# A scratch tensor and a stream shuffle at the head of the vector program of the feed-forward pass that prepares the weights

A Trainium2 kernel in raw Bass, reviewed for correctness before it was run.

## The reference

~~~python
import numpy as np
import jax
import jax.numpy as jnp
def _softmax(x, axis=-1):
    return jax.nn.softmax(x, axis=axis)
def _gelu(x):
    return jax.nn.gelu(x, approximate=True)
def _silu(x):
    return jax.nn.silu(x)
def _sigmoid(x):
    return jax.nn.sigmoid(x)
def _layernorm(x, axis=-1, eps=1e-05):
    m = jnp.mean(x, axis=axis, keepdims=True)
    v = jnp.var(x, axis=axis, keepdims=True)
    return (x - m) / jnp.sqrt(v + eps)
def _scatter_add(tgt, idx, src, axis=0):
    return tgt.at[idx].add(src)
def _segment_sum(src, seg, n):
    return jax.ops.segment_sum(src, seg, n)
kernel_name = 'mk_macaron_d1_jaxref_r4_6227c6'
def setup_inputs(seed: int=0):
    np.random.seed(seed)
    _w = jnp.asarray
    def _L0_attn_setup():
        import jax, jax.numpy as jnp
        import numpy as np
        LAMBDA_0 = 1.0
        EPS = 1e-06
        key = jax.random.key(seed)
        ks = jax.random.split(key, 5)
        B, T, D, H = (4, 512, 256, 128)
        x = jax.random.normal(ks[0], (B, T, D), dtype=jnp.float32)
        Wq = jax.random.normal(ks[1], (H, D), dtype=jnp.float32) * D ** (-0.5)
        Wk = jax.random.normal(ks[2], (H, D), dtype=jnp.float32) * D ** (-0.5)
        Wv = jax.random.normal(ks[3], (H, D), dtype=jnp.float32) * D ** (-0.5)
        Wo = jax.random.normal(ks[4], (D, H), dtype=jnp.float32) * H ** (-0.5)
        bq = jnp.zeros((H,), jnp.float32)
        bk = jnp.zeros((H,), jnp.float32)
        bv = jnp.zeros((H,), jnp.float32)
        bo = jnp.zeros((D,), jnp.float32)
        return {'x': x, 'Wq': Wq, 'bq': bq, 'Wk': Wk, 'bk': bk, 'Wv': Wv, 'bv': bv, 'Wo': Wo, 'bo': bo}
    _L0_attn_in = _L0_attn_setup()
    def _L0_ffn_setup():
        import jax, jax.numpy as jnp
        import numpy as np
        EMB = 256
        FF = 4 * EMB
        def _ternary(w):
            scale = jnp.maximum(jnp.mean(jnp.abs(w)), 1e-08)
            w_t = jnp.clip(jnp.round(w / scale), -1.0, 1.0)
            return w + jax.lax.stop_gradient(w_t - w)
        key = jax.random.key(seed)
        kx, k1, k2, kb1, kb2 = jax.random.split(key, 5)
        x = jax.random.normal(kx, (4, 512, EMB), dtype=jnp.float32)
        lim1 = 1.0 / np.sqrt(EMB)
        lim2 = 1.0 / np.sqrt(FF)
        W1 = jax.random.uniform(k1, (FF, EMB), jnp.float32, -lim1, lim1)
        b1 = jax.random.uniform(kb1, (FF,), jnp.float32, -lim1, lim1)
        W2 = jax.random.uniform(k2, (EMB, FF), jnp.float32, -lim2, lim2)
        b2 = jax.random.uniform(kb2, (EMB,), jnp.float32, -lim2, lim2)
        return {'x': x, 'W1': W1, 'b1': b1, 'W2': W2, 'b2': b2}
    _L0_ffn_in = _L0_ffn_setup()
    _d = {'L0_attn_x': _L0_attn_in['x'], 'L0_attn_Wq': _L0_attn_in['Wq'], 'L0_attn_bq': _L0_attn_in['bq'], 'L0_attn_Wk': _L0_attn_in['Wk'], 'L0_attn_bk': _L0_attn_in['bk'], 'L0_attn_Wv': _L0_attn_in['Wv'], 'L0_attn_bv': _L0_attn_in['bv'], 'L0_attn_Wo': _L0_attn_in['Wo'], 'L0_attn_bo': _L0_attn_in['bo'], 'L0_ffn_W1': _L0_ffn_in['W1'], 'L0_ffn_b1': _L0_ffn_in['b1'], 'L0_ffn_W2': _L0_ffn_in['W2'], 'L0_ffn_b2': _L0_ffn_in['b2']}
    _x0 = _d['L0_attn_x']
    _d['L0_attn_x'] = jax.random.normal(jax.random.fold_in(jax.random.key(seed), 1), (8, 1024, 256), dtype=_x0.dtype)
    del _x0
    return _d
def reference(L0_attn_x, L0_attn_Wq, L0_attn_bq, L0_attn_Wk, L0_attn_bk, L0_attn_Wv, L0_attn_bv, L0_attn_Wo, L0_attn_bo, L0_ffn_W1, L0_ffn_b1, L0_ffn_W2, L0_ffn_b2):
    def _L0_attn_ref(x, Wq, bq, Wk, bk, Wv, bv, Wo, bo):
        import jax, jax.numpy as jnp
        import numpy as np
        LAMBDA_0 = 1.0
        EPS = 1e-06
        B, T, D = x.shape
        H = Wq.shape[0]
        Q = jnp.einsum('btd,hd->bth', x, Wq) + bq
        K = jnp.einsum('btd,hd->bth', x, Wk) + bk
        V = jnp.einsum('btd,hd->bth', x, Wv) + bv
        A0 = jnp.broadcast_to(jnp.eye(H, dtype=jnp.float32) / LAMBDA_0, (B, H, H))
        M0 = jnp.zeros((B, H, H), jnp.float32)
        def step(carry, qkv):
            A, M = carry
            q, k, v = qkv
            s_t = jnp.sum(k * q, axis=-1, keepdims=True)
            u = k / (jnp.linalg.norm(k, axis=-1, keepdims=True) + EPS)
            Au = jnp.einsum('bij,bj->bi', A, u)
            denom = 1.0 + jnp.sum(u * Au, axis=-1, keepdims=True)
            A = A - jnp.einsum('bi,bj->bij', Au, Au) / denom[..., None]
            z = Au / denom
            alpha = s_t * z
            M = M + jnp.einsum('bi,bj->bij', v, alpha)
            o = jnp.einsum('bij,bj->bi', M, q)
            return ((A, M), o)
        qkv = (jnp.swapaxes(Q, 0, 1), jnp.swapaxes(K, 0, 1), jnp.swapaxes(V, 0, 1))
        _, O = jax.lax.scan(step, (A0, M0), qkv)
        O = jnp.swapaxes(O, 0, 1)
        return jnp.einsum('bth,dh->btd', O, Wo) + bo
    def _L0_ffn_ref(x, W1, b1, W2, b2):
        import jax, jax.numpy as jnp
        import numpy as np
        EMB = 256
        FF = 4 * EMB
        def _ternary(w):
            scale = jnp.maximum(jnp.mean(jnp.abs(w)), 1e-08)
            w_t = jnp.clip(jnp.round(w / scale), -1.0, 1.0)
            return w + jax.lax.stop_gradient(w_t - w)
        h = jnp.einsum('bsd,fd->bsf', x, _ternary(W1)) + b1
        h = jax.nn.gelu(h, approximate=False)
        out = jnp.einsum('bsf,df->bsd', h, _ternary(W2)) + b2
        return out
    x = L0_attn_x
    x = x + 0.5 * _L0_ffn_ref(_layernorm(x, axis=-1), L0_ffn_W1, L0_ffn_b1, L0_ffn_W2, L0_ffn_b2)
    x = x + _L0_attn_ref(_layernorm(x, axis=-1), L0_attn_Wq, L0_attn_bq, L0_attn_Wk, L0_attn_bk, L0_attn_Wv, L0_attn_bv, L0_attn_Wo, L0_attn_bo)
    x = x + 0.5 * _L0_ffn_ref(_layernorm(x, axis=-1), L0_ffn_W1, L0_ffn_b1, L0_ffn_W2, L0_ffn_b2)
    return x
_drawn_inputs = setup_inputs
def setup_inputs(seed=0):
    import zlib
    import numpy as np
    out = dict(_drawn_inputs(seed))
    spreads = {'L0_attn_bq': (0.0, 0.1),
     'L0_attn_bk': (0.0, 0.1),
     'L0_attn_bv': (0.0, 0.1),
     'L0_attn_bo': (0.0, 2.0)}
    factors = {'L0_ffn_b1': 8.0, 'L0_ffn_b2': 200.0}
    for name, (base, spread) in spreads.items():
        noise = np.random.default_rng([zlib.crc32(name.encode()), seed]).standard_normal(out[name].shape)
        drawn = base * np.exp(spread * noise) if base else spread * noise
        out[name] = jnp.asarray(drawn.astype(out[name].dtype))
    for name, factor in factors.items():
        out[name] = (out[name] * factor).astype(out[name].dtype)
    return out
~~~

## The kernel before

This version passed the check below.

Parts that the change does not touch are left out, as marked.

~~~python
from contextlib import ExitStack
import concourse.bass as bass
from concourse import mybir
F32 = mybir.dt.float32
F16 = mybir.dt.float16
ALU = mybir.AluOpType
ACT = mybir.ActivationFunctionType
AX_X = mybir.AxisListType.X
P = 128
BATCH, T, D = 8, 1024, 256
H = 128
FF = 1024
DC = D // P
FC = FF // P
TOKENS = BATCH * T
BLOCK = 512
BT = BLOCK // P
NBLOCK = TOKENS // BLOCK
CHUNKS = T // P
NP = BATCH * CHUNKS
GROUP = 4
NG = NP // GROUP
HC = CHUNKS // 2
NSTEP = 2 * BATCH
LN_EPS = 1e-5
NORM_EPS = 1e-6
W = 32
RW = W // 2
NW = P // W
def wait(eng, sem, value):
    if not isinstance(value, int) or value > 0:
        eng.wait_ge(sem, value)
class Step:
    def __init__(self, pair, parity):
        self.pair, self.s, self.n = pair, parity, pair * 2 + parity
    def later(self, k):
        p = self.s + k
        return Step(self.pair + p // 2, p % 2)
def steps(eng, count, body, head=3, tail=1):
    for n in range(head):
        body(Step(n // 2, n % 2))
    with eng.Fori(head // 2, (count - tail) // 2) as m:
        body(Step(m, 1))
        body(Step(m + 1, 0))
    for n in range(count - tail, count):
        body(Step(n // 2, n % 2))
def is_first(st):
    return isinstance(st.n, int) and st.n == 0
def is_last(st, count):
    return isinstance(st.n, int) and st.n == count - 1
def constants(nc, ctx, c):
    def sb(name, shape, dt=F32):
        return ctx.enter_context(nc.sbuf_tensor(name, shape, dt))
    c.w1 = sb("w1_ternary", [P, DC, FF], F16)
    c.w2 = sb("w2_ternary", [P, FC, D], F16)
    c.b1 = sb("b1_columns", [P, FC])
    c.hb2 = sb("half_b2_rows", [P, D])
    c.ident = sb("ident", [P, P])
    c.ident16 = sb("ident16", [P, P], F16)
    c.causal = sb("causal", [P, P])
    c.minus_half = sb("minus_half", [P, BT])
    c.eps = sb("ln_eps", [P, BT])
    c.plus_half = sb("plus_half", [P, BT])
    c.R = [sb(f"lane_rows{i}", [P, W, 2 * W]) for i in range(2)]
    c.lane_ident = sb("lane_ident", [P, RW, W])
class Preparation:
    def __init__(self, nc, ctx, a, c, ps):
        def tmp(name, shape, dt=F32):
            return ctx.enter_context(nc.sbuf_tensor(name, shape, dt))
        def sem(name):
            return ctx.enter_context(nc.semaphore(name))
        self.nc, self.a, self.c = nc, a, c
        self.raw = [tmp("w1_raw", [P, DC * FF]), tmp("w2_raw", [P, FC * D])]
        self.tern = [c.w1[:].rearrange("p c f -> p (c f)"), c.w2[:].rearrange("p c d -> p (c d)")]
        self.absw = tmp("abs_w", [P, 2, 2048])
        self.part = tmp("partial_sums", [P, 2, 32])
        self.colsum = tmp("column_sums", [P, 2])
        self.mean_w = tmp("mean_weights", [P, P])
        self.thr = tmp("thresholds", [P, 2, 2])
        self.below = tmp("below", [P, 2, 2048])
        self.b2_rows = tmp("b2_rows", [P, D])
        self.ps = ps
        self.w_in = [sem("prep_w1_in"), sem("prep_w2_in")]
        self.small_in = sem("prep_small_in")
        self.abs_done = sem("prep_abs_done")
        self.dve = sem("prep_dve_chain")
        self.links = 0
        self.sums_done = sem("prep_sums_done")
        self.mean_done = sem("prep_mean_done")
        self.pool = sem("prep_pool_chain")
        self.consts_done = sem("prep_constants_done")
        self.hb2_done = sem("prep_half_b2_done")
        self.ready = [sem("prep_w1_ready"), sem("prep_w2_ready")]
    def load(self, sp, i):
        view = self.a["W2T" if i else "W1T"].rearrange("(c p) f -> p c f", p=P)
        sp.dma_start(self.raw[i][:].rearrange("p (c f) -> p c f", c=FC if i else DC), view
                     ).then_inc(self.w_in[i], 16)
    def load_small(self, sp):
        sp.dma_start(self.c.b1[:], self.a["b1"]).then_inc(self.small_in, 16)
        sp.dma_start(self.b2_rows[:], self.a["b2"].partition_broadcast(P)).then_inc(self.small_in, 16)
    def absolute(self, act):
        nc = self.nc
        for i in range(2):
            act.wait_ge(self.w_in[i], 16)
            for half in (slice(0, 1024), slice(1024, 2048)):
                nc.scalar.activation(self.absw[:, i, half], self.raw[i][:, half], ACT.Abs).then_inc(self.abs_done, 1)
        act.wait_ge(self.small_in, 32)
        nc.scalar.mul(self.c.hb2[:], self.b2_rows[:], 0.5).then_inc(self.hb2_done, 1)
    def link(self, v, ins):
        self.links += 1
        ins.then_inc(self.dve, 1)
        v.wait_ge(self.dve, self.links)
    def sums(self, v, i):
        nc = self.nc
        for h in range(2):
            v.wait_ge(self.abs_done, 2 * i + h + 1)
            ins = nc.vector.tensor_reduce(
                self.part[:, i, 16 * h:16 * h + 16],
                self.absw[:, i, 1024 * h:1024 * h + 1024].rearrange("p (a b) -> p a b", b=64), AX_X, ALU.add)
        self.link(v, ins)
        nc.vector.tensor_reduce(self.colsum[:, i:i + 1], self.part[:, i], AX_X, ALU.add).then_inc(self.sums_done, 1)
    def mean(self, pe, i):
        pe.wait_ge(self.consts_done, 1)
        pe.wait_ge(self.sums_done, i + 1)
        self.nc.tensor.matmul(self.ps[i], self.mean_w[:], self.colsum[:, i:i + 1], start=True, stop=True
                              ).then_inc(self.mean_done, 1)
    def threshold(self, v, i):
        nc, thr = self.nc, self.thr
        v.wait_ge(self.mean_done, i + 1)
        self.link(v, nc.vector.tensor_scalar(thr[:, 0, i:i + 1], self.ps[i], 1e-8, 0.5, ALU.max, ALU.mult))
        self.link(v, nc.vector.tensor_scalar(thr[:, 1, i:i + 1], thr[:, 0, i:i + 1], -1.0, None, ALU.mult))
    def compare(self, v, i):
        self.link(v, self.nc.vector.tensor_scalar(self.below[:, i], self.raw[i][:], self.thr[:, 1, i:i + 1], None,
                                                  ALU.is_lt))
    def ternary(self, v, i):
        nc, thr = self.nc, self.thr
        nc.vector.scalar_tensor_tensor(out=self.tern[i], in0=self.raw[i][:], scalar=thr[:, 0, i:i + 1],
                                       in1=self.below[:, i], op0=ALU.is_gt, op1=ALU.subtract
                                       ).then_inc(self.ready[i], 1)
    def constants(self, pool):
        nc, c = self.nc, self.c
        nc.gpsimd.memset(c.minus_half[:], -0.5)
        nc.gpsimd.memset(c.eps[:], LN_EPS)
        nc.gpsimd.memset(c.plus_half[:], 0.5)
        nc.gpsimd.memset(self.mean_w[:], 1.0 / (FF * D))
        nc.gpsimd.memset(c.ident[:], 0.0)
        nc.gpsimd.memset(c.causal[:], 1.0).then_inc(self.pool, 1)
        pool.wait_ge(self.pool, 1)
        nc.gpsimd.affine_select(out=c.ident[:], in_=c.ident[:], compare_op=ALU.not_equal, fill=1.0,
                                base=0, pattern=[[1, P]], channel_multiplier=-1)
        nc.gpsimd.affine_select(out=c.causal[:], in_=c.causal[:], compare_op=ALU.is_ge, fill=0.0,
                                base=0, pattern=[[1, P]], channel_multiplier=-1).then_inc(self.pool, 1)
        pool.wait_ge(self.pool, 2)
        nc.gpsimd.tensor_copy(c.ident16[:], c.ident[:]).then_inc(self.consts_done, 1)
        pool.wait_ge(self.consts_done, 1)
    def leaf_constants(self, pool):
        nc, c = self.nc, self.c
        nc.gpsimd.memset(c.lane_ident[:], 0.0)
        for i in range(2):
            nc.gpsimd.memset(c.R[i][:], 0.0).then_inc(self.pool, 1)
        pool.wait_ge(self.pool, 4)
        for h in range(2):
            half = c.lane_ident[h * NP:(h + 1) * NP]
            nc.gpsimd.affine_select(out=half, in_=half, compare_op=ALU.not_equal, fill=1.0, base=h,
                                    pattern=[[2, RW], [-1, W]], channel_multiplier=0).then_inc(self.pool, 1)
        pool.wait_ge(self.pool, 6)
def feed_forward(nc, name, src, dst, c, a=None):
    x_v = src.rearrange("(n p t) d -> n p t d", p=P, t=BT)
    o_v = dst.rearrange("(n p t) d -> n p t d", p=P, t=BT)
    with ExitStack() as ctx:
        def sb(what, shape, dt=F32):
            return ctx.enter_context(nc.sbuf_tensor(f"{name}_{what}", shape, dt))
        def psum(what, shape, dt=F32):
            return ctx.enter_context(nc.psum_tensor(f"{name}_{what}", shape, dt))
        def sem(what):
            return ctx.enter_context(nc.semaphore(f"{name}_{what}"))
        x = [sb(f"x{s}", [P, BT, D]) for s in range(2)]
        bn = sb("bn", [P, BT, 6])
        gate = sb("gate", [P, 1])
        mv = sb("mean_var", [P, BT, 2])
        ve = sb("var_eps", [P, BT])
        rstd = sb("rstd", [P, BT])
        xn = sb("xn", [P, BT, D])
        xh = sb("xn_high", [P, BT, D], F16)
        xl = sb("xn_rest", [P, BT, D], F16)
        xTh = [sb(f"xT_high{s}", [P, BT, DC, P], F16) for s in range(2)]
        xTl = [sb(f"xT_rest{s}", [P, BT, DC, P], F16) for s in range(2)]
        hh = [sb(f"h_high{s}", [P, FC, BLOCK], F16) for s in range(2)]
        hl = [sb(f"h_rest{s}", [P, FC, BLOCK], F16) for s in range(2)]
        xb = [sb(f"x_plus_bias{s}", [P, BT, D]) for s in range(2)]
        xo = [sb(f"x_out{s}", [P, BT, D]) for s in range(2)]
        ps_h = [psum(f"ps_h{i}", [P, BLOCK]) for i in range(4)]
        ps_y = [psum(f"ps_y{i}", [P, D]) for i in range(2)]
        x_in = [sem(f"x_in{s}") for s in range(2)]
        bn_done = sem("bn_done")
        stats_done = sem("stats_done")
        ve_done = sem("ve_done")
        rstd_done = sem("rstd_done")
        xn_done = sem("xn_done")
        xh_done = sem("xh_done")
        xl_done = sem("xl_done")
        xb_done = sem("xb_done")
        turned = [sem(f"turned{s}") for s in range(2)]
        h_done = sem("h_done")
        g_done = sem("g_done")
        hl_done = sem("hl_done")
        y_done = sem("y_done")
        xo_done = sem("xo_done")
        stored = [sem(f"stored{s}") for s in range(2)]
        prep = Preparation(nc, ctx, a, c, [y[:, 0:1] for y in ps_y]) if a is not None else None
        def crossed(eng, st):
            if not is_first(st):
                before = st.later(-1)
                eng.wait_ge(turned[before.s], 32 * (before.pair + 1))
        def two_ahead(st):
            return not isinstance(st.n, int) or st.n + 2 < NBLOCK
        def run(eng, step):
            steps(eng, NBLOCK, step, tail=3)
        with nc.Block() as block:
            @block.sync
            def _(sp):
                def load(st):
                    if not (isinstance(st.n, int) and st.n < 2):
                        wait(sp, xn_done, st.n - 1)
                        wait(sp, xb_done, st.n - 1)
                    sp.dma_start(x[st.s][:], x_v[st.n]).then_inc(x_in[st.s], 16)
                def turn(st):
                    sp.wait_ge(xh_done, st.n + 1)
                    if not is_first(st):
                        wait(sp, h_done, FC * (st.n - 1))
                    sp.dma_start_transpose(xTh[st.s][:].rearrange("p t d x -> p (t d) x"),
                                           xh[:].rearrange("p t d -> p (t d)")).then_inc(turned[st.s], 16)
                    sp.wait_ge(xl_done, st.n + 1)
                    sp.dma_start_transpose(xTl[st.s][:].rearrange("p t d x -> p (t d) x"),
                                           xl[:].rearrange("p t d -> p (t d)")).then_inc(turned[st.s], 16)
                def step(st):
                    if not is_last(st, NBLOCK):
                        turn(st.later(1))
                    if two_ahead(st):
                        load(st.later(2))
                load(Step(0, 0))
                if prep:
                    prep.load(sp, 0)
                    prep.load(sp, 1)
                    prep.load_small(sp)
                load(Step(0, 1))
                turn(Step(0, 0))
                for n in range(NBLOCK):
                    step(Step(n // 2, n % 2))
            @block.vector
            def _(v):
                def stats(st):
                    v.wait_ge(x_in[st.s], 16 * (st.pair + 1))
                    for t in range(BT):
                        i = nc.vector.bn_stats(bn[:, t], x[st.s][:, t])
                    i.then_inc(bn_done, 1)
                    v.wait_ge(bn_done, st.n + 1)
                    wait(v, rstd_done, st.n)
                    nc.vector.memset(gate[:], 0.0)
                    for t in range(BT):
                        i = nc.vector.bn_aggr(mv[:, t], bn[:, t])
                    i.then_inc(stats_done, 1)
                def normalise(st):
                    v.wait_ge(rstd_done, st.n + 1)
                    wait(v, xh_done, st.n)
                    wait(v, xl_done, st.n)
                    for t in range(BT):
                        i = nc.vector.tensor_scalar(xn[:, t], x[st.s][:, t], mv[:, t, 0:1], rstd[:, t:t + 1],
                                                    ALU.subtract, ALU.mult)
                    i.then_inc(xn_done, 1)
                def rest(st, f):
                    v.wait_ge(g_done, FC * st.n + f + 1)
                    if f == 0:
                        wait(v, y_done, BT * (st.n - 1)) if not is_first(st) else None
                    nc.vector.tensor_tensor(hl[st.s][:, f], ps_h[f % 4][:], hh[st.s][:, f],
                                            ALU.subtract).then_inc(hl_done, 1)
                def finish(st, t):
                    v.wait_ge(y_done, BT * st.n + t + 1)
                    if t == 0:
                        v.wait_ge(xb_done, st.n + 1)
                        wait(v, stored[st.s], st.pair * 16)
                    nc.vector.scalar_tensor_tensor(out=xo[st.s][:, t], in0=ps_y[t % 2][:], scalar=0.5,
                                                   in1=xb[st.s][:, t], op0=ALU.mult, op1=ALU.add
                                                   ).then_inc(xo_done, 1)
                def step(st):
                    first, last, prev = is_first(st), is_last(st, NBLOCK), st.later(-1)
                    if not last:
                        normalise(st.later(1))
                    for f in range(FC):
                        rest(st, f)
                        if not first and f in (2, 4, 6):
                            finish(prev, (f - 2) // 2)
                        if first and prep:
                            if f == 1:
                                prep.threshold(v, 1)
                            elif f == 4:
                                prep.compare(v, 1)
                            elif f == 6:
                                prep.ternary(v, 1)
                        if f == 6 and two_ahead(st):
                            stats(st.later(2))
                    if not first:
                        finish(prev, BT - 1)
                stats(Step(0, 0))
                if prep:
                    prep.sums(v, 0)
                normalise(Step(0, 0))
                if prep:
                    prep.threshold(v, 0)
                    prep.compare(v, 0)
                    prep.ternary(v, 0)
                    prep.sums(v, 1)
                stats(Step(0, 1))
                run(v, step)
                for t in range(BT):
                    finish(Step((NBLOCK - 1) // 2, (NBLOCK - 1) % 2), t)
            @block.gpsimd
            def _(pool):
                def rsqrt(st):
                    pool.wait_ge(stats_done, st.n + 1)
                    nc.gpsimd.tensor_tensor(ve[:], mv[:, :, 1], c.eps[:], ALU.add).then_inc(ve_done, 1)
                    pool.wait_ge(ve_done, st.n + 1)
                    wait(pool, xn_done, st.n)
                    nc.gpsimd.tensor_tensor(rstd[:], ve[:], c.minus_half[:], ALU.pow).then_inc(rstd_done, 1)
                def split(st):
                    pool.wait_ge(xh_done, st.n + 1)
                    crossed(pool, st)
                    nc.gpsimd.tensor_tensor(xl[:], xn[:], xh[:], ALU.subtract).then_inc(xl_done, 1)
                def add_bias(st):
                    pool.wait_ge(x_in[st.s], 16 * (st.pair + 1))
                    wait(pool, xo_done, BT * (st.n - 1)) if not is_first(st) else None
                    nc.gpsimd.tensor_tensor(xb[st.s][:], x[st.s][:],
                                            c.hb2[:].unsqueeze(1).to_broadcast([P, BT, D]),
                                            ALU.add).then_inc(xb_done, 1)
                def step(st):
                    if not is_last(st, NBLOCK):
                        split(st.later(1))
                    add_bias(st)
                    if two_ahead(st):
                        rsqrt(st.later(2))
                if prep:
                    prep.constants(pool)
                rsqrt(Step(0, 0))
                split(Step(0, 0))
                if prep:
                    pool.wait_ge(xl_done, 1)
                    prep.leaf_constants(pool)
                    pool.wait_ge(prep.hb2_done, 1)
                rsqrt(Step(0, 1))
                run(pool, step)
            @block.scalar
            def _(act):
                def high(st):
                    act.wait_ge(xn_done, st.n + 1)
                    crossed(act, st)
                    nc.scalar.activation(xh[:], xn[:], ACT.Copy).then_inc(xh_done, 1)
                def gelu(st, f):
                    act.wait_ge(h_done, FC * st.n + f + 1)
                    if f == 0:
                        wait(act, y_done, BT * (st.n - 1)) if not is_first(st) else None
                    nc.scalar.activation(hh[st.s][:, f], ps_h[f % 4][:], ACT.Gelu, bias=c.b1[:, f:f + 1])
                    nc.scalar.activation(ps_h[f % 4][:], ps_h[f % 4][:], ACT.Gelu,
                                         bias=c.b1[:, f:f + 1]).then_inc(g_done, 1)
                def store(st):
                    wait(act, xo_done, BT * (st.n + 1))
                    act.dma_start(o_v[st.n], xo[st.s][:]).then_inc(stored[st.s], 16)
                def step(st):
                    late = st.later(-2)
                    for f in range(FC):
                        gelu(st, f)
                        if f == 2 and not (isinstance(st.n, int) and st.n < 2):
                            store(late)
                        if f == 0 and not is_last(st, NBLOCK):
                            high(st.later(1))
                if prep:
                    prep.absolute(act)
                high(Step(0, 0))
                run(act, step)
                store(Step(NBLOCK // 2 - 1, 0))
                store(Step(NBLOCK // 2 - 1, 1))
                for s in range(2):
                    act.wait_ge(stored[s], 16 * NBLOCK // 2)
            @block.tensor
            def _(pe):
                def first_product(st, f):
                    if f == 0:
                        pe.wait_ge(turned[st.s], 32 * (st.pair + 1))
                    if not (is_first(st) and f < 4):
                        pe.wait_ge(hl_done, FC * st.n + f - 3)
                    k = 0
                    for d in range(DC):
                        for part in (xTh, xTl):
                            ins = nc.tensor.matmul(ps_h[f % 4][:], c.w1[:, d, f * P:(f + 1) * P], part[st.s][:, :, d],
                                                   start=(k == 0), stop=(k == 2 * DC - 1))
                            k += 1
                    ins.then_inc(h_done, 1)
                def second_product(st, t, half):
                    if t == 0 and half == 0:
                        pe.wait_ge(hl_done, FC * (st.n + 1))
                        if prep and is_first(st):
                            pe.wait_ge(prep.ready[1], 1)
                    if half == 0 and not (is_first(st) and t < 2):
                        pe.wait_ge(xo_done, BT * st.n + t - 1)
                    for f in range(half * FC // 2, (half + 1) * FC // 2):
                        for part in (hh, hl):
                            ins = nc.tensor.matmul(ps_y[t % 2][:], part[st.s][:, f, t * P:(t + 1) * P], c.w2[:, f],
                                                   start=(f == 0 and part is hh), stop=(f == FC - 1 and part is hl))
                    if half:
                        ins.then_inc(y_done, 1)
                def step(st):
                    first, last, prev = is_first(st), is_last(st, NBLOCK), st.later(-1)
                    for f in range(FC):
                        first_product(st, f)
                        if not first and f > 0:
                            second_product(prev, (f - 1) // 2, (f - 1) % 2)
                    if not first:
                        second_product(prev, BT - 1, 1)
                if prep:
                    prep.mean(pe, 0)
                if prep:
                    prep.mean(pe, 1)
                    pe.wait_ge(prep.ready[0], 1)
                run(pe, step)
                for t in range(BT):
                    for half in range(2):
                        second_product(Step((NBLOCK - 1) // 2, (NBLOCK - 1) % 2), t, half)
def keys(nc, x1, m, c, a):
    x_v = x1.rearrange("(n c t) d -> n t c d", c=HC, t=P)
    uT_v = m.uT.rearrange("(c b) i j -> b i c j", b=BATCH)
    with ExitStack() as ctx:
        def sb(what, shape, dt=F32):
            return ctx.enter_context(nc.sbuf_tensor(f"keys_{what}", shape, dt))
        def psum(what, shape, dt=F32):
            return ctx.enter_context(nc.psum_tensor(f"keys_{what}", shape, dt))
        def sem(what):
            return ctx.enter_context(nc.semaphore(f"keys_{what}"))
        w = sb("wk", [P, DC, H])
        bias = sb("bk", [P, H])
        x = [sb(f"x{s}", [P, HC, D]) for s in range(2)]
        bn = sb("bn", [P, HC, 6])
        gate, no_sum = sb("gate", [P, 1]), sb("no_sum", [P, 1])
        mv = sb("mean_var", [P, HC, 2])
        ve = sb("var_eps", [P, HC])
        rstd = sb("rstd", [P, HC])
        xn = sb("xn", [P, HC, D])
        aT = [sb(f"aT{s}", [P, HC, DC, P]) for s in range(2)]
        k = [sb(f"k{s}", [P, HC, H]) for s in range(2)]
        junk = sb("junk", [P, HC, H])
        ksq = sb("k_squared", [P, HC])
        norm = sb("k_norm", [P, HC])
        norm_eps = sb("k_norm_eps", [P, HC])
        rnorm = sb("k_norm_inverse", [P, HC])
        u = [sb(f"u{s}", [P, HC, H]) for s in range(2)]
        uT = [sb(f"uT{s}", [P, HC, P]) for s in range(2)]
        ps_a = psum("ps_a", [P, HC, DC, P])
        ps_k = [psum(f"ps_k{s}", [P, HC, H]) for s in range(2)]
        ps_u = psum("ps_u", [P, HC, P])
        ps_p = [psum(f"ps_p{s}", [P, HC, P]) for s in range(2)]
        w_in = sem("w_in")
        x_in = [sem(f"x_in{s}") for s in range(2)]
        kk_start = sem("kk_start")
        bn_done = sem("bn_done")
        stats_done = sem("stats_done")
        ve_done = sem("ve_done")
        rstd_done = sem("rstd_done")
        xn_done = sem("xn_done")
        ta_done = sem("ta_done")
        aT_done = sem("aT_done")
        product_done = sem("k_product")
        k_done = sem("k_done")
        ksq_done = sem("ksq_done")
        norm_done = sem("norm_done")
        norm_eps_done = sem("norm_eps_done")
        rnorm_done = sem("rnorm_done")
        u_done = sem("u_done")
        tu_done = sem("tu_done")
        uT_done = sem("uT_done")
        p_done = sem("p_done")
        kk_done = sem("kk_done")
        aT_stored = [sem(f"aT_stored{s}") for s in range(2)]
        uT_stored = [sem(f"uT_stored{s}") for s in range(2)]
        def stage(st, lag, what):
            at = st.later(lag)
            if not isinstance(at.n, int) or 0 <= at.n < NSTEP:
                what(at)
        def run(eng, step, tail=4):
            steps(eng, NSTEP + 3, step, head=5, tail=tail)
        with nc.Block() as block:
            @block.sync
            def _(sp):
                def load(st):
                    if not (isinstance(st.n, int) and st.n < 2):
                        wait(sp, xn_done, st.n - 1)
                    sp.dma_start(x[st.s][:], x_v[st.n]).then_inc(x_in[st.s], 16)
                def store_a(st):
                    sp.wait_ge(aT_done, 2 * (st.n + 1))
                    sp.dma_start(m.aT[st.n], aT[st.s][:]).then_inc(aT_stored[st.s], 16)
                def store_u(st):
                    sp.wait_ge(uT_done, st.n + 1)
                    sp.dma_start(uT_v[st.pair, :, HC * st.s:HC * st.s + HC], uT[st.s][:]
                                 ).then_inc(uT_stored[st.s], 16)
                def step(st):
                    stage(st, 2, load)
                    stage(st, -1, store_a)
# ... lines 505 to 671 left out
LEAF_IN, LEAF_OUT, TURN_N, SCHUR, FIRST, ROWS, COLUMNS, QV, DOTS = (
# ... lines 673 to 685 left out
QV_MAX = 6
BANKS = 4
# ... lines 688 to 711 left out
def factorise(nc, name, end, m, c, a=None):
# ... lines 713 to 715 left out
    with ExitStack() as ctx:
        def sb(what, shape, dt=F32):
            return ctx.enter_context(nc.sbuf_tensor(f"{name}_{what}", shape, dt))
        def psum(what, shape, dt=F32):
            return ctx.enter_context(nc.psum_tensor(f"{name}_{what}", shape, dt))
        def sem(what):
            return ctx.enter_context(nc.semaphore(f"{name}_{what}"))
# ... lines 723 to 725 left out
        Y = [sb(f"Y{i}", [P, 512]) for i in range(2)]
# ... lines 727 to 738 left out
        YV = {w: sb(f"Yd_and_V{w}", [P, NP, w]) for w in (32, 64)}
        ps_lane = psum("ps_lane", [P, 2, 512])
        M = ps_lane[:].rearrange("p a (b x) -> p (a b) x", x=2 * W)
# ... lines 742 to 773 left out
        with nc.Block() as block:
# ... lines 775 to 836 left out
            def _(v):
# ... lines 838 to 842 left out
                def leaf(index, o):
                    r = leaf_number(o)
                    R = c.R[r % 2]
# ... lines 846 to 1096 left out
def gram(nc, m, c):
    uT_v, UA_v = (y.rearrange("(g k) i j -> g i k j", k=GROUP) for y in (m.uT, m.UA))
    with ExitStack() as ctx:
        def sb(what, shape, dt=F32):
            return ctx.enter_context(nc.sbuf_tensor(f"gram_{what}", shape, dt))
        def psum(what):
            return [ctx.enter_context(nc.psum_tensor(f"gram_{what}{i}", [P, GROUP, P], F32)) for i in range(2)]
        def sem(what):
            return ctx.enter_context(nc.semaphore(f"gram_{what}"))
# ... lines 1106 to 1227 left out
def outputs(nc, x1, x2, m, c, a):
    x_v, o_v = (y.rearrange("(b c t) d -> c t b d", b=BATCH, t=P) for y in (x1, x2))
    UA_v, qT_v, v_v = (y.rearrange("(g k) i j -> g i k j", k=GROUP) for y in (m.UA, m.qT, m.v))
    with ExitStack() as ctx:
        def sb(what, shape, dt=F32):
            return ctx.enter_context(nc.sbuf_tensor(f"out_{what}", shape, dt))
        def psum(what, shape):
            return ctx.enter_context(nc.psum_tensor(f"out_{what}", shape, F32))
        def sem(what):
            return ctx.enter_context(nc.semaphore(f"out_{what}"))
# ... lines 1238 to 1424 left out
def macaron(nc, a, out):
    def dram(name, shape):
        return nc.dram_tensor(name, shape, F32, kind="Internal").ap()
# ... lines 1428 to 1431 left out
    with ExitStack() as ctx:
# ... lines 1433 to 1435 left out
        with ExitStack() as own:
            m.KK, m.Tn, m.Tt = (own.enter_context(nc.sbuf_tensor(n, [P, NP, P], F32)) for n in ("KK", "Tn", "Tt"))
            m.dinv, m.ndinv = (own.enter_context(nc.sbuf_tensor(n, [P, NP], F32)) for n in ("dinv", "minus_dinv"))
            m.knorm, m.uq = (own.enter_context(nc.sbuf_tensor(n, [P, NP], F32)) for n in ("k_norms", "u_dot_q"))
# ... lines 1440 to 1445 left out
def kernel(**inputs):
# ... lines 1447 to 1464 left out
    for k, v in laid.items():
        arrays[f"in_{k}"] = np.ascontiguousarray(v)
        aps[k] = nc.dram_tensor(f"in_{k}", v.shape, _mybir.dt.from_np(v.dtype), kind="ExternalInput").ap()
    out = nc.dram_tensor("out_x", (TOKENS, D), F32, kind="ExternalOutput").ap()
# ... lines 1469 to 1472 left out
~~~

## The change

The change gives the feed-forward pass a small scratch tensor, `gate2`, of 32 fp32 columns on all 128 partitions. In the pass that also prepares the ternary weights, the Vector engine starts with a stream shuffle over that tensor in place. Its mask repeats the first sixteen rows of each group of 32 partitions over the other sixteen. Nothing consumes the result, so the arithmetic of the network stays as it was and the shuffle runs ahead of the first block's statistics.

~~~diff
--- before.py
+++ after.py
@@ -176,8 +176,9 @@
             return ctx.enter_context(nc.semaphore(f"{name}_{what}"))
         x = [sb(f"x{s}", [P, BT, D]) for s in range(2)]
         bn = sb("bn", [P, BT, 6])
         gate = sb("gate", [P, 1])
+        gate2 = sb("gate2", [P, 32])
         mv = sb("mean_var", [P, BT, 2])
         ve = sb("var_eps", [P, BT])
         rstd = sb("rstd", [P, BT])
         xn = sb("xn", [P, BT, D])
@@ -300,8 +301,10 @@
                         if f == 6 and two_ahead(st):
                             stats(st.later(2))
                     if not first:
                         finish(prev, BT - 1)
+                if prep:
+                    nc.vector.stream_shuffle(gate2[:], gate2[:], [16 * 0 + i % 16 for i in range(32)])
                 stats(Step(0, 0))
                 if prep:
                     prep.sums(v, 0)
                 normalise(Step(0, 0))
~~~

## The check

The check is the build for the chip, then a run in the instruction-level simulator with its race detector on. The run must end, and the outputs must be finite and agree with the reference within bounds. The ways it can end:

A. it passes
B. a data race: two accesses to the same memory (SBUF, PSUM or DRAM) that nothing orders, a PSUM bank conflict among them
C. a semaphore race: a wait that different increments can meet, or an increment or clear that is not ordered with a wait and can change what the wait sees
D. deadlock or hang: instructions wait on each other for ever, whether the build finds the cycle, the simulator stops, or the run times out
E. NaN or inf turns up in an output or on the way
F. wrong values: finite, but they differ from the reference by more than the check allows
G. a read of memory that was never written or still holds another tile's data, or an access out of bounds
H. the build refuses the kernel: no space, an operand or instruction that the hardware rules do not allow, or a check of the builder such as low-precision accumulation
I. the chip stops the program with an error

## The review, before the run

The change adds one allocation and one instruction, so the review asks what that instruction reads, what it writes, what orders it, and whether it fits and builds.

**Contents of `gate2`.** The tensor is made by `gate2 = sb("gate2", [P, 32])`, and `sb` only reserves space. The one other line that names it is `nc.vector.stream_shuffle(gate2[:], gate2[:], [16 * 0 + i % 16 for i in range(32)])`. It is both source and destination there, so its first access is a read.

No memset, DMA or copy fills it beforehand. The neighbouring `gate` differs: its only visible use in this function is `nc.vector.memset(gate[:], 0.0)`, which is a write.

**Could the bytes have been written earlier under another name?** The shuffle runs only under `if prep:`, in the pass that builds the weights. `constants` only allocates. Its memsets are issued by `prep.constants(pool)` and `prep.leaf_constants(pool)` inside this same block, into other live tensors.

The shuffle precedes `stats(Step(0, 0))`, so it is the Vector engine's first instruction in the block. The loads in flight then fill `x[0]`, `x[1]`, `raw`, `b1` and `b2_rows`, none of which overlaps `gate2`.

All 128 × 32 fp32 words are therefore untouched, and the simulator holds NaN there. The mask picks source rows 0 to 15 of each quadrant, all unwritten as well. The instruction reads never-written memory and would write NaN back.

**Does it matter that the result is dead?** No later line reads `gate2`, so no NaN can reach `out_x`, and the final comparison alone would not notice. The risk is the simulator's treatment of the operand when the shuffle executes. If it objects to an unwritten source, the run stops at the first Vector instruction. If it only tests the result for finiteness, it stops there with a NaN. If it does neither, the kernel passes.

**Ordering and races.** Only the Vector engine touches `gate2`, once, so no other instruction in the block conflicts. When the space is reused after the block, the case is the same as for `gate`. Safe.

**Semaphores.** The shuffle carries no `then_inc` and has no wait before it. `prep.dve` and `self.links` are unchanged, because `link` is not called. `bn_done`, `stats_done`, `rstd_done` and the `x_in` counts are as before. No new wait exists that could block. Safe.

**SBUF space.** `gate2` costs 128 bytes per partition. The constants take about 29 KB, with `lane_rows` the largest at 16 KB. The feed-forward tensors take about 74 KB and the preparation tensors about 51 KB, which makes roughly 154 KB. The Trainium skill's SBUF page puts usable space on trn2 at about 208 KiB per partition. Safe, and the second pass needs less.

**Legality.** Source and destination have the same shape, dtype and start partition, so swapped argument order would make no difference. The mask has 32 entries, all from 0 to 15. The Trainium skill's GPSIMD page says the Vector engine's stream shuffle permutes and broadcasts, so repeated entries are plausible. The operand covers whole quadrants. The in-place form and the builder's signature cannot be confirmed from the text, so a small build risk remains.

**PSUM, numerics, other engines.** No PSUM bank, matmul flag, activation or DMA changes. A short extra instruction only delays `stats(Step(0, 0))`, which is gated by semaphores.

**Least trusted place.** The source operand `gate2[:]` of the shuffle has no writer anywhere. A memset of `gate2` before it, with a semaphore wait between the two, would close the question.

Chances: A 0.16, B 0.01, C 0.01, D 0.01, E 0.21, F 0.01, G 0.49, H 0.09, I 0.01.

Forecast: G

## The result

The version read memory that it had not written, or went out of bounds.

~~~text
RuntimeError: Attempt to read data for sbuf tensor ffn1_gate2 (id: 23) accessed memory that's uninitialized
~~~

## The repair

A later version passed the same check. Against the failing version:

~~~diff
--- before.py
+++ after.py
@@ -297,19 +297,19 @@
                             elif f == 4:
                                 prep.compare(v, 1)
                             elif f == 6:
                                 prep.ternary(v, 1)
                         if f == 6 and two_ahead(st):
                             stats(st.later(2))
                     if not first:
                         finish(prev, BT - 1)
                 if prep:
-                    nc.vector.stream_shuffle(gate2[:], gate2[:], [16 * 0 + i % 16 for i in range(32)])
+                    v.wait_ge(prep.consts_done, 1); nc.vector.stream_shuffle(gate2[:], c.ident[:, 0:32], [16 * 0 + i % 16 for i in range(32)])
                 stats(Step(0, 0))
                 if prep:
                     prep.sums(v, 0)
                 normalise(Step(0, 0))
                 if prep:
                     prep.threshold(v, 0)
                     prep.compare(v, 0)
                     prep.ternary(v, 0)
                     prep.sums(v, 1)
~~~

## Why

**The fault.** The change allocates a scratch tensor with `gate2 = sb("gate2", [P, 32])`, which reserves space and writes nothing. Its only other mention in `feed_forward` is `nc.vector.stream_shuffle(gate2[:], gate2[:], [16 * 0 + i % 16 for i in range(32)])`. That one instruction uses the tensor as destination and as source, so the first access to the bytes is a read.

**Order of events.**

1. The vector program of the preparing pass begins at the line under `if prep:`, ahead of `stats(Step(0, 0))`. Nothing comes before the shuffle in that program, and it has no wait.
2. The other engines' programs in this block do not name `gate2`. The loads fill `x`, `raw`, `b1` and `b2_rows`, and the Pool engine fills the constants.
3. The shuffle fetches its source and finds bytes that nothing has written. The simulator stops with `Attempt to read data for sbuf tensor ffn1_gate2 (id: 23) accessed memory that's uninitialized`.

The message does not name the instruction. It names the tensor, and only one instruction in the printed function reads that tensor. The prefix `ffn1_` fits `f"{name}_{what}"`.

That nothing reads the result does not help. The check is on the read of the operand, not on any use of what comes out.

**The repair.** One line changes, and it does two things.

- The source becomes `c.ident[:, 0:32]`. That tensor is written whole by `nc.gpsimd.memset(c.ident[:], 0.0)` and then by the first `affine_select`. This removes the uninitialised read. `gate2` stays as destination and is still never written beforehand, and that version passes. So the unwritten destination was not the trouble, only the unwritten source.
- `v.wait_ge(prep.consts_done, 1)` orders the new read after its writer on another engine. The single increment of `consts_done` is on the copy `nc.gpsimd.tensor_copy(c.ident16[:], c.ident[:])`. That copy is issued after `pool.wait_ge(self.pool, 2)`, hence after both `affine_select` instructions. Without the wait, the first vector instruction would read `ident` with nothing ordering it against the Pool engine's writes (not run).

The wait cannot block for ever. `prep.constants(pool)` opens the Pool program and waits only on Pool's own semaphores.

This cures the read rather than hiding it: the source now holds defined values when it is read. The shuffle's result still goes to a tensor that nobody reads. The mask, the allocation and the rest of the quoted context are unchanged in the version that passes.

**What is not settled.** A memset of `gate2` followed by a semaphore wait, with the in-place shuffle kept, was not run. Whether the shuffle is sound with one tensor as both source and destination is therefore not shown, since the failing run stopped at the uninitialised read and the repair separates the two.

## On a chip

Probably only the checker objects: the shuffle would move whatever bytes lay in that space, and no line of `feed_forward` reads `gate2` afterwards, so the outputs would not depend on them. This rests on the code. Nothing shown says what SBUF holds before its first write, or that a chip reports such a read.

## The review in hindsight

The review named the cause and the letter. The deciding step was to list every line that names `gate2` and to notice of the shuffle that "It is both source and destination there, so its first access is a read." It then kept apart the two questions of whether the result matters and whether the operand may be read. That kept the dead result from closing the suspicion.

Its 0.21 on E covered a simulator that would judge the result and not the operand. The message shows that the operand was checked.

Its statement that all the words were untouched went a little beyond the printed code, because part of `macaron` is left out. The run confirmed that bytes the shuffle read were uninitialised. Its suggested cure, a memset and a wait, differs from the repair and was not run. The repair shows that the check passes when the shuffle has an initialised and ordered source in another tensor.

## What to carry to other kernels

When a change adds a scratch tensor, find its first access in program order. If that access is an instruction that names the tensor as both input and output, the tensor needs a writer that is ordered before it. A result that nobody uses does not excuse its operands, because the simulator checks the read itself. When the source is replaced by a tensor that another engine fills, add a wait on a semaphore raised once the last write to it has completed, as the repair does with `consts_done`.
